# A change to a kernel

A Trainium2 kernel in raw Bass. Each change is traced through the code before it is run; then its result is given, and at the end why.

## The inputs

From the reference program:

~~~python
kernel_name = 'mk_macaron_d2_jaxref_r8_c251b0'
~~~

The reference program's inputs, by name, type and shape:

~~~text
L0_attn_hidden_states: float32 [4, 512, 128]
L0_attn_wq: float32 [128, 1024]
L0_attn_wk: float32 [128, 1024]
L0_attn_wv: float32 [128, 1024]
L0_attn_wo: float32 [1024, 128]
L0_attn_rel_emb: float32 [32, 16]
L0_ffn_W_r: float32 [128, 128]
L0_ffn_W_k: float32 [128, 128]
L0_ffn_W_v: float32 [128, 128]
L0_ffn_mu_r: float32 [128]
L0_ffn_mu_k: float32 [128]
L1_attn_Wz: float32 [128, 128]
L1_attn_bz: float32 [128]
L1_attn_Wh: float32 [128, 128]
L1_attn_bh: float32 [128]
L1_attn_gamma: float32 [128]
L1_attn_beta: float32 [128]
L1_ffn_wqkv: float32 [2, 128, 1536]
L1_ffn_q_scale: float32 [2, 64]
L1_ffn_k_scale: float32 [2, 64]
L1_ffn_wo: float32 [2, 512, 128]
L1_ffn_ln_g: float32 [2, 128]
L1_ffn_ln_b: float32 [2, 128]
L1_ffn_w1: float32 [2, 128, 682]
L1_ffn_b1: float32 [2, 682]
L1_ffn_w2: float32 [2, 341, 128]
L1_ffn_b2: float32 [2, 128]
~~~

## The kernel

This version passes the check below. Parts that the changes do not touch are left out, as marked.

~~~python
from contextlib import ExitStack
import concourse.bass as bass
from concourse import mybir
from concourse.alu_op_type import AluOpType as ALU
F32 = mybir.dt.float32
ACT = mybir.ActivationFunctionType
AX_X = mybir.AxisListType.X
P = 128
D = 128
B, T = 4, 512
NT = T // P
PADT = T + 1
LN_EPS = 1e-5
H5, DK = 16, 64
PAIRS = H5 // 2
BUCKETS = 32
BW = T + (NT - 1) * P
DELTAS = 2 * T
DEPTH, H8, INNER, WIN = 2, 8, 512, 64
KEYS = WIN + P
HID = 341
HIDP = 384
HB = HIDP // P
MASKED = -1.0e30
# ... lines 25 to 29 left out
C_B1 = C_B2 + DEPTH
# ... lines 31 to 33 left out
LA_QK, LA_V, LA_S, LA_PT, LA_O = 0, 2, 3, 5, 7
class Kernel:
    def __init__(self, nc, ctx, dram):
        self.nc, self.ctx, self.dram = nc, ctx, dram
        self.ps = ctx.enter_context(nc.psum_tensor("ps", [P, 8, 512], F32))
# ... lines 39 to 42 left out
        self.centre = self.consts[:, P:2 * P]
        self.average = self.consts[:, 2 * P:3 * P]
        self.mask = self.consts[:, 3 * P:3 * P + KEYS]
        self.rope = self.sb("rope", [P, 4, NT, DK])
        self.vec = self.sb("vec", [P, NVEC + 4])
        self.small_w = self.sb("small_w", [P, 5, P])
        self.arena = self.sb("arena", [P, 44000])
# ... lines 50 to 55 left out
    def sem(self, name):
        return self.ctx.enter_context(self.nc.semaphore(name))
    def shared(self, name):
        if name not in self.shared_sems:
            self.shared_sems[name] = self.sem(name)
        return self.shared_sems[name]
    def carve(self, *shape):
        n = 1
        for s in shape:
            n *= s
        flat = self.arena[:, self.top:self.top + n]
        self.top += n
        assert self.top <= 44000, self.top
        if len(shape) == 1:
            return flat
        names = "abcd"[:len(shape)]
        return flat.rearrange(f"p ({' '.join(names)}) -> p {' '.join(names)}",
                              **{k: v for k, v in zip(names[1:], shape[1:])})
    def vcol(self, c):
        return self.vec[:, c:c + 1]
def wait_apart(k, eng, name, sem, value):
    eng.wait_ge(sem, value)
    eng.sem_inc(k.held[name], 1)
class LayerNorm:
    def __init__(self, k, src, dst, gate, eps=LN_EPS):
        self.k, self.src, self.dst, self.gate, self.eps = k, src, dst, gate, eps
        self.n0 = B * len(k.norms)
        k.norms.append(self)
        self.centred, self.squared, self.variance, self.logged, self.rstd_ready, self.ready = (
            k.shared(f"norm_{n}") for n in ("centred", "squared", "variance", "logged", "rstd", "ready"))
# ... lines 86 to 113 left out
class ChannelMix:
# ... lines 115 to 117 left out
        self.scaled = k.shared("mix_scaled")
        self.mixed = k.shared("mix_mixed")
        self.projected = k.shared("mix_projected")
        self.gated = k.shared("mix_gated")
        self.relued = k.shared("mix_relued")
        self.squared = k.shared("mix_squared")
# ... lines 124 to 134 left out
    def act(self, act):
        k, nc = self.k, self.k.nc
        for b in range(B):
            act.wait_ge(*self.ready(b))
            for j, c in enumerate((C_MUR, C_MUK)):
                nc.scalar.activation(self.mu_h[:, j, b, :], k.y[:, b, 1:PADT], ACT.Copy,
                                     scale=k.vcol(c)).then_inc(self.scaled, 1)
# ... lines 142 to 187 left out
class MinGru:
# ... lines 189 to 191 left out
        self.gated = k.sem(f"{name}_gated")
# ... lines 193 to 212 left out
    def act(self, act):
        k, nc = self.k, self.k.nc
        for b in range(B):
            act.wait_ge(self.projected, 2 * b + 2)
            nc.scalar.activation(self.pos[:, b, :], k.ps[:, 2 * b + 1, :], ACT.Relu, bias=k.vcol(C_BH)).then_inc(self.relued, 1)
            nc.scalar.activation(self.low[:, b, :], k.ps[:, 2 * b + 1, :], ACT.Relu, bias=k.vcol(C_NBH),
                                 scale=-1.0).then_inc(self.relued, 1)
            nc.scalar.activation(self.decay[:, b, :], k.ps[:, 2 * b, :], ACT.Sigmoid, bias=k.vcol(C_NBZ),
                                 scale=-1.0).then_inc(self.gated, 1)
# ... lines 222 to 249 left out
def tiles(a):
    return a.rearrange("p (t c) -> p t c", c=P)
def reversed_tiles(a):
    return tiles(a)[:, :, ::-1]
class T5Attention:
    TILES = 2 * NT
# ... lines 256 to 258 left out
        sem = lambda n: k.sem(f"{name}_{n}")
        self.wq, self.wk, self.wv = k.carve(H5 * DK), k.carve(H5 * DK), k.carve(H5 * DK)
        self.wo = k.carve(PAIRS, P)
# ... lines 262 to 265 left out
        self.bias = k.carve(2, 2, BW)
# ... lines 267 to 286 left out
        self.scored, self.biased, self.exped = sem("scored"), sem("biased"), sem("exped")
# ... lines 288 to 290 left out
        self.done, self.last = self.added, B * PAIRS + 1
    def sp(self, sp):
# ... lines 293 to 303 left out
        rows = d["rel_rows"]
        for h in range(H5):
            shifted = bass.AP(tensor=rows.tensor, offset=h * DELTAS, ap=[[1, P], [1, BW]])
            sp.dma_start(self.bias_all[:, h, :], shifted).then_inc(self.bias_loaded, 16)
    def stage_proj(self, pool, s, pair):
# ... lines 309 to 311 left out
        for n, w in enumerate((self.wq, self.wk, self.wv)):
            last = nc.gpsimd.tensor_copy(self.wp[:, s, n, :], w[:, bass.ds(j * P, P)])
        last.then_inc(self.proj_staged, 1)
    def stage_out(self, pool, s, pair):
# ... lines 316 to 318 left out
        last = nc.gpsimd.tensor_copy(self.bias[:, s, :, :], self.bias_all[:, bass.ds(2 * j, 2), :])
# ... lines 320 to 340 left out
    def pe(self, pe):
        k, nc, ps = self.k, self.k.nc, self.k.ps
# ... lines 343 to 345 left out
        for j in range(2):
            last = nc.tensor.matmul(ps[0:H5, j, :], self.rel, self.onehot[0:BUCKETS, j * 512:(j + 1) * 512], start=True, stop=True)
# ... lines 348 to 355 left out
        def v_proj(s, n, x0):
            pe.wait_ge(self.x0_read, x0)
            for t in range(NT):
                last = nc.tensor.matmul(X0[:, t * P:(t + 1) * P], self.hid[:, s, t * P:(t + 1) * P], self.wp[:, s, 2, :],
                                        start=True, stop=True)
            last.then_inc(self.v_made, 1)
        def score(t, it):
            s, h, qt = t // 8, t % 8 // NT, t % NT
            if t % 8 == 0:
                pe.wait_ge(self.k_read, 2 * it + s + 1)
            pe.wait_ge(self.biased, 16 * it + (1 if t < 3 else t - 1))
            nc.tensor.matmul(ps[:, T5_S + t % 3, :], self.q[h * DK:(h + 1) * DK, s, qt * P:(qt + 1) * P],
                             self.kk[h * DK:(h + 1) * DK, s, :], start=True, stop=True).then_inc(self.scored, 1)
        def turn(t, it):
            pe.wait_ge(self.exped, 16 * it + t + 1)
            pe.wait_ge(self.turn_odd if t % 2 else self.turn_even, 8 * it + t // 2 + 1)
            for c in range(NT):
                last = nc.tensor.transpose(ps[:, T5_PT + t % 2, c * P:(c + 1) * P], self.e[:, t % 3, c * P:(c + 1) * P], k.ident)
            last.then_inc(self.turned, 1)
        def weigh(t, it):
# ... lines 376 to 379 left out
            for c in range(NT):
                last = nc.tensor.matmul(ps[:, T5_O, qt * P + h * DK:qt * P + (h + 1) * DK], self.pt[:, t % 2, c, :],
                                        self.v[:, s, c, h * DK:(h + 1) * DK], start=(c == 0), stop=(c == NT - 1))
            last.then_inc(self.weighted, 1)
        def turn_out(s, it, x0):
            pe.wait_ge(self.normed, 2 * it + s + 2)
            pe.wait_ge(self.x0_read, x0)
            for t in range(NT):
                last = nc.tensor.transpose(X0[:, t * P:(t + 1) * P], self.on[:, t * P:(t + 1) * P], k.ident)
            last.then_inc(self.o_turned, 1)
        def project_out(s, it, x0, kn):
            pe.wait_ge(self.x0_read, x0)
            pe.wait_ge(self.k_read, kn)
            pe.wait_ge(self.out_staged, 2 * it + s + 1)
            nc.tensor.matmul(X1, self.wos[:, s, :], self.ot, start=True, stop=True).then_inc(self.o_made, 1)
# ... lines 395 to 425 left out
    def act(self, act):
        k, nc, ps = self.k, self.k.nc, self.k.ps
# ... lines 428 to 438 left out
        def copy_v(s, n):
            act.wait_ge(self.v_made, n + 1)
            nc.scalar.activation(self.v[:, s, :, :].rearrange("p a b -> p (a b)"), X0, ACT.Copy).then_inc(self.x0_read, 1)
        def exp(t, it):
            act.wait_ge(self.biased, 16 * it + t + 2)
            if t >= 3:
                act.wait_ge(self.turned, 16 * it + t - 2)
            nc.scalar.activation(self.e[:, t % 3, :], self.neg[:, t % 2, :], ACT.Exp, bias=self.nmax[:, t:t + 1], scale=-1.0,
                                 accum_out=self.sums[:, t:t + 1]).then_inc(self.exped, 1)
# ... lines 448 to 451 left out
        def copy_out(n):
            act.wait_ge(self.o_turned, n + 1)
            nc.scalar.activation(reversed_tiles(self.ot), tiles(X0), ACT.Copy).then_inc(self.x0_read, 1)
# ... lines 455 to 476 left out
    def dve(self, dve):
        k, nc, ps = self.k, self.k.nc, self.k.ps
        for sem in (self.biased, self.turn_even, self.normed, self.added):
            dve.sem_inc(sem, 1)
        def add_bias(t, it):
# ... lines 482 to 486 left out
            wait_apart(k, dve, "dve", self.scored, 16 * it + t + 1)
            u = (NT - 1 - qt) * P
            nc.vector.tensor_tensor_reduce(out=self.neg[:, t % 2, :], in0=ps[:, T5_S + t % 3, :], in1=self.bias[:, s, h, u:u + T],
                                           scale=-1.0, scalar=3.0e38, op0=ALU.add, op1=ALU.min,
                                           accum_out=self.nmax[:, t:t + 1]).then_inc(self.biased, 1)
# ... lines 492 to 494 left out
        def normalise(s, it):
# ... lines 496 to 500 left out
            heads = lambda a: a.rearrange("p (t h d) -> p t h d", h=2, d=DK)
            each = r.rearrange("p (h t) -> p t h", h=2).unsqueeze(3).to_broadcast([P, NT, 2, DK])
            nc.vector.tensor_tensor(heads(self.on), heads(ps[:, T5_O, :]), each, ALU.mult).then_inc(self.normed, 1)
        def add_out(s, it):
            dve.wait_ge(self.o_made, 2 * it + s + 1)
            xb = k.x[:, it // 4, :]
            nc.vector.tensor_tensor(xb, ps[:, T5_X1, :], xb, ALU.add).then_inc(self.added, 1)
        with dve.Fori(0, B * PAIRS // 2) as it:
            for t in range(self.BODY):
                add_bias(t, it)
                if t >= 2 and t % 2 == 0:
                    copy_turned(t - 2, it)
                if t == 11:
                    normalise(0, it)
                if t == 13:
                    add_out(0, it)
            copy_turned(14, it)
            normalise(1, it)
            add_out(1, it)
        dve.wait_ge(self.proj_staged, B * PAIRS + 2)
        dve.wait_ge(self.out_staged, B * PAIRS + 1)
class LocalLayers:
    HEADS = 2 * H8
# ... lines 524 to 529 stand in the diff
        self.k, self.ready = k, ready
        name = f"local{use}"
        self.use = use
        sem = lambda n: k.sem(f"{name}_{n}")
        self.wqkv = k.carve(3, INNER)
        self.wo = k.carve(INNER // P, P)
        self.w1 = k.carve(2, HIDP)
        self.w2 = k.carve(HB, P)
        self.scales = k.carve(DEPTH, 2, 2, DK)
        self.lvec = k.carve(3 + 2 * HB)
        self.table = k.carve(4, NT, DK)
        self.h = k.carve(2, P)
        self.raw = k.carve(2, self.HEADS, DK)
        self.sq = k.carve(self.HEADS, DK)
        self.ss = k.carve(2, self.HEADS)
        self.ln = k.carve(2, self.HEADS)
        self.rn = k.carve(2, self.HEADS)
# ... lines 547 to 553 stand in the diff
        self.e = k.carve(4, 2 * P)
        self.sums = k.carve(H8)
        self.rsum = k.carve(H8)
        self.pt = k.carve(2, 2, 2, P)
# ... lines 558 to 572 stand in the diff
        self.cos_made, self.sin_made, self.rotated, self.normed = sem("cos_made"), sem("sin_made"), sem("rotated"), sem("normed")
        self.turned_qk = sem("turned_qk")
        self.half_scored = sem("half_scored")
        self.scored, self.biased, self.exped, self.turned = sem("scored"), sem("biased"), sem("exped"), sem("turned")
# ... lines 577 to 583 stand in the diff
    def is_done(self, b):
        return self.done, B * self.use + b + 1
    def sp(self, sp):
        d = self.k.dram
# ... lines 588 to 599 stand in the diff
        nc.gpsimd.memset(self.e[:, :, 0:WIN], 0.0).then_inc(self.zeroed, 1)
        nc.gpsimd.memset(self.z[:, :, 0:1], 0.0).then_inc(self.zeroed, 1)
        pool.wait_ge(self.zeroed, 2 * self.use + 2)
        def shift(n, l, b, i):
            s = i % 2
            if n is not None:
                wait_apart(k, pool, "pool", self.v_made, self.PROJ * l + n)
            nc.gpsimd.tensor_copy(self.h[0:D // 2, s, :], k.y[0:D // 2, b, 1 + i * P:1 + (i + 1) * P]).then_inc(self.low_made, 1)
            count = n if n is not None else i
# ... lines 609 to 617 stand in the diff
            raw = self.raw[:, i % 2, :, :]
            nc.gpsimd.tensor_tensor(self.sq, raw, raw, ALU.mult).then_inc(self.squared, 1)
        def rotate_cos(n, l, i):
            wait_apart(k, pool, "pool", self.rotated, self.ROT * l + n + 1)
            for a in range(2):
                heads = slice(a * H8, (a + 1) * H8)
                table = self.table[:, 2 * a, i, :].unsqueeze(1).to_broadcast([P, H8, DK])
                last = nc.gpsimd.tensor_tensor(self.cosp[:, heads, :], self.raw[:, i % 2, heads, :], table, ALU.mult)
            last.then_inc(self.cos_made, 1)
# ... lines 627 to 659 stand in the diff
            nc.tensor.matmul(ps[:, LA_QK + 1, :], self.h[:, i % 2, :], self.wqkv[:, 1, :], start=True, stop=True).then_inc(self.qk_made, 1)
        def project_v(n, l, i):
            pe.wait_ge(self.v_read, self.PROJ * l + n + 1)
            nc.tensor.matmul(ps[:, LA_V, :], self.h[:, i % 2, :], self.wqkv[:, 2, :], start=True, stop=True).then_inc(self.v_made, 1)
        def turn_qk(n, use, l, i):
            pe.wait_ge(self.normed, self.ROT * l + n + 1)
            pe.wait_ge(self.qk_read, self.READS * l + use + 1)
            for j in range(self.HEADS // 2):
# ... lines 668 to 689 stand in the diff
            for j in range(2):
                for c in range(0 if i > 0 else 1, 2):
                    e = self.e[:, (2 * hp + j) % 4, c * P:(c + 1) * P]
                    last = nc.tensor.transpose(ps[:, LA_PT + hp % 2, (2 * j + c) * P:(2 * j + c + 1) * P], e, k.ident)
            last.then_inc(self.turned, 1)
        def weigh(hp, m, l, i):
            pe.wait_ge(self.pt_odd if hp % 2 else self.pt_even, 2 * (self.TILES * l + m) + hp // 2 + 2)
            if hp == 0:
                pe.wait_ge(self.attended, self.TILES * l + m + 1)
            for j in range(2):
                h = 2 * hp + j
                out = O[:, h * DK:(h + 1) * DK]
                if i > 0:
                    nc.tensor.matmul(out, self.pt[:, hp % 2, j, 0, :], self.v[:, i - 1, h * DK:(h + 1) * DK], start=True, stop=False)
                last = nc.tensor.matmul(out, self.pt[:, hp % 2, j, 1, :], self.v[:, i, h * DK:(h + 1) * DK], start=(i == 0), stop=True)
            if hp == self.PAIR - 1:
                last.then_inc(self.weighted, 1)
        def turn_out(m, l):
            pe.wait_ge(self.o_normed, self.TILES * l + m + 1)
            for j in range(INNER // P):
                last = nc.tensor.transpose(O[:, j * P:(j + 1) * P], self.on[:, j * P:(j + 1) * P], k.ident)
            last.then_inc(self.o_turned, 1)
        def project_out(m, l):
            pe.wait_ge(self.o_read, self.TILES * l + m + 1)
# ... lines 714 to 734 stand in the diff
            last.then_inc(self.down_made, 1)
        with pe.Fori(0, DEPTH) as l:
            pe.wait_ge(self.attn_loaded, 32 * l + 32)
            project_q(0, 0, l, 0)
            project_k(0, l, 0)
            project_v(0, l, 0)
            project_q(1, 1, l, 1)
            project_k(1, l, 1)
            project_v(1, l, 1)
            turn_qk(0, 2, l, 0)
            with pe.Fori(0, B) as b:
# ... lines 746 to 779 stand in the diff
                up(b, l)
                down(b - 1, l)
            down(B - 1, l)
    def act(self, act):
        k, nc, ps = self.k, self.k.nc, self.k.ps
        QK = ps[:, LA_QK:LA_QK + 2, :].rearrange("p a b -> p (a b)")
        for s in (self.qk_read, self.v_read, self.pt_odd):
            act.sem_inc(s, 1)
        def copy_raw(n, l, i):
            act.wait_ge(self.qk_made, self.PROJ * l + n + 1)
            if not isinstance(n, int):
                act.wait_ge(self.rotated, self.ROT * l + n)
            nc.scalar.activation(self.raw[:, i % 2, :, :].rearrange("p h d -> p (h d)"), QK, ACT.Copy).then_inc(self.qk_read, 1)
        def copy_v(n, l, i):
            act.wait_ge(self.v_made, self.PROJ * l + n + 2)
            nc.scalar.activation(self.v[:, i, :], ps[:, LA_V, :], ACT.Copy).then_inc(self.v_read, 1)
        def invert(n, l, i):
            s = i % 2
            act.wait_ge(self.summed, self.PROJ * l + n + 2)
            nc.scalar.activation(self.ln[:, s, :], self.ss[:, s, :], ACT.Ln, scale=65536.0).then_inc(self.logged, 1)
            act.wait_ge(self.logged, self.ROT * l + n + 1)
# ... lines 801 to 807 stand in the diff
                act.wait_ge(self.biased, H8 * (self.TILES * l + m) + h + 4)
                if hp >= 2 and j == 0:
                    act.wait_ge(self.turned, self.PAIR * (self.TILES * l + m) + hp - 1)
                c = 0 if i > 0 else WIN
                nc.scalar.activation(self.e[:, h % 4, WIN + c:2 * P], self.neg[:, h, c:KEYS], ACT.Exp,
                                     bias=self.nmax[:, h:h + 1], scale=-1.0, accum_out=self.sums[:, h:h + 1]).then_inc(self.exped, 1)
        def copy_turned(hp, m, l, i):
            act.wait_ge(self.turned, self.PAIR * (self.TILES * l + m) + hp + 1)
            c = 0 if i > 0 else 1
            nc.scalar.activation(self.pt[:, hp % 2, :, c:2, :], turned_bank(ps, hp)[:, :, c:2, :], ACT.Copy).then_inc(self.pt_odd, 1)
        def copy_out(m, l):
            act.wait_ge(self.o_turned, self.TILES * l + m + 1)
            nc.scalar.activation(self.ot.rearrange("p a b -> p (a b)"), ps[:, LA_O, :], ACT.Copy).then_inc(self.o_read, 1)
        act.wait_ge(self.zeroed, 2 * self.use + 2)
        with act.Fori(0, DEPTH) as l:
            act.preload_act_table_set("natural_log_exp_and_others")
            copy_raw(0, l, 0)
            copy_v(0, l, 0)
            copy_raw(1, l, 1)
            copy_v(1, l, 1)
            invert(0, l, 0)
            copy_qk(0, l, 0)
            with act.Fori(0, B) as b:
                for i in range(NT):
# ... lines 832 to 872 stand in the diff
            ss = self.ss[:, i % 2, :]
            nc.vector.tensor_reduce(ss, self.sq, AX_X, ALU.add).then_inc(self.steps, 1)
            dve.wait_ge(self.steps, self.PROJ * l + n + 1)
            nc.vector.tensor_scalar(ss, ss, 1e-24, None, ALU.max).then_inc(self.summed, 1)
        def rotate_sin(n, l, i):
            half = DK // 2
            for a in range(2):
                heads = slice(a * H8, (a + 1) * H8)
                for c in range(2):
                    to, frm = slice(c * half, (c + 1) * half), slice((1 - c) * half, (2 - c) * half)
                    table = self.table[:, 2 * a + 1, i, to].unsqueeze(1).to_broadcast([P, H8, half])
                    last = nc.vector.tensor_tensor(self.sinp[:, heads, to], self.raw[:, i % 2, heads, frm], table, ALU.mult)
            last.then_inc(self.sin_made, 1)
        def rotate_add(n, l, i):
            dve.wait_ge(self.cos_made, self.ROT * l + n + 1)
            dve.wait_ge(self.sin_made, self.ROT * l + n + 1)
            flat = lambda a: a.rearrange("p h d -> p (h d)")
            nc.vector.tensor_tensor(flat(self.rot[:, i % 2, :, :]), flat(self.cosp), flat(self.sinp), ALU.add).then_inc(self.rotated, 1)
        def normalise_qk(n, l, i):
            dve.wait_ge(self.rotated, self.ROT * l + n + 2)
            dve.wait_ge(self.inverted, self.ROT * l + n + 1)
            rot = self.rot[:, i % 2, :, :]
            nc.vector.tensor_tensor(rot, rot, self.rn[:, i % 2, :].unsqueeze(2).to_broadcast([P, self.HEADS, DK]),
                                    ALU.mult).then_inc(self.normed, 1)
        def mask(hp, m, l, i):
            wait_apart(k, dve, "dve", self.scored, self.PAIR * (self.TILES * l + m) + hp + 1)
            for j in range(2):
                h = 2 * hp + j
                c = 0 if i > 0 else WIN
                nc.vector.tensor_tensor_reduce(out=self.neg[:, h, c:KEYS], in0=ps[:, LA_S + hp % 2, j * KEYS + c:(j + 1) * KEYS],
                                               in1=k.mask[:, c:KEYS], scale=-1.0, scalar=3.0e38, op0=ALU.add, op1=ALU.min,
                                               accum_out=self.nmax[:, h:h + 1]).then_inc(self.biased, 1)
        def copy_turned(hp, m, l, i):
            dve.wait_ge(self.turned, self.PAIR * (self.TILES * l + m) + hp + 1)
            c = 0 if i > 0 else 1
            nc.vector.tensor_copy(self.pt[:, hp % 2, :, c:2, :], turned_bank(ps, hp)[:, :, c:2, :]).then_inc(self.pt_even, 1)
        def normalise_out(m, l):
            dve.wait_ge(self.exped, H8 * (self.TILES * l + m + 1))
            nc.vector.reciprocal(self.rsum, self.sums).then_inc(self.rsummed, 1)
            dve.wait_ge(self.rsummed, self.TILES * l + m + 1)
            dve.wait_ge(self.weighted, self.TILES * l + m + 1)
            heads = lambda a: a.rearrange("p (h d) -> p h d", d=DK)
            nc.vector.tensor_tensor(heads(self.on), heads(ps[:, LA_O, :]), self.rsum.unsqueeze(2).to_broadcast([P, H8, DK]),
                                    ALU.mult).then_inc(self.o_normed, 1)
        def add_out(m, l, b, i):
# ... lines 918 to 933 stand in the diff
            normalise_qk(0, l, 0)
            sum_squares(1, l, 1)
            with dve.Fori(0, B) as b:
                for i in range(NT):
                    m = NT * b + i
                    args = (m, l, i)
                    nxt = (m + 1, l, (i + 1) % NT)
# ... lines 941 to 968 stand in the diff
    def finish(self, dve, b, l):
        k, nc = self.k, self.k.nc
        dve.wait_ge(self.down_made, B * l + b + 1)
        nc.vector.scalar_tensor_tensor(out=k.y[:, b, 1:PADT], in0=k.ps[:, 6 + b % 2, :], scalar=self.lvec[:, 2:3],
                                       in1=self.z[:, b, 1:PADT], op0=ALU.add, op1=ALU.add).then_inc(self.layer_done, 1)
def turned_bank(ps, hp):
    return ps[:, LA_PT + hp % 2, :].rearrange("p (j c t) -> p j c t", j=2, c=2)
def build(nc, dram):
    with ExitStack() as ctx:
        k = Kernel(nc, ctx, dram)
        x_loaded = [k.sem(f"x_loaded{b}") for b in range(B)]
        prepared = k.sem("prepared")
        stored = k.sem("stored")
        plan = []
        gate = lambda b: (x_loaded[b], 16)
        def norm(gate, base):
            k.top = base
            s = LayerNorm(k, lambda b: k.x[:, b, :], lambda b: k.y[:, b, 1:PADT], gate)
# ... lines 987 to 997 left out
        norm(lambda b: (t5.done, t5.last), t5.staged_to)
# ... lines 999 to 1006 left out
        with nc.Block() as block:
            @block.sync
            def _(sp):
                sp.dma_start(k.consts[:, :], dram["consts"]).then_inc(k.loaded, 16)
# ... lines 1011 to 1053 left out
def buckets_of(np):
    rel = np.arange(-(T - 1), T)
    half = BUCKETS // 2
# ... lines 1057 to 1060 left out
def shape_constants(np):
    ident = np.eye(P, dtype=np.float32)
    average = np.full((P, P), 1.0 / P, np.float32)
    q, c = np.arange(P)[:, None], np.arange(KEYS)[None, :]
    mask = np.where((c >= q) & (c <= q + WIN), 0.0, MASKED).astype(np.float32)
    consts = np.concatenate([ident, ident - average, average, mask], axis=1)
    f = np.float32
    half = np.arange(0, DK, 2, dtype=f)
# ... lines 1069 to 1073 left out
    scale = base[None, :].astype(np.float64) ** power[:, None]
    cos, sin = np.cos(freqs.astype(np.float64)), np.sin(freqs.astype(np.float64))
    two = lambda a, b: np.concatenate([a, b], axis=1)
    tables = [two(cos * scale, cos * scale) * 8.0, two(-sin * scale, sin * scale) * 8.0,
# ... lines 1078 to 1082 left out
def kernel(**inputs):
# ... lines 1084 to 1091 left out
    w1 = a["L1_ffn_w1"].reshape(DEPTH, D, 2, HID)
    vec = np.concatenate([col(a["L0_ffn_mu_r"]), col(a["L0_ffn_mu_k"]), col(a["L1_attn_bz"]), col(a["L1_attn_bh"]),
# ... lines 1094 to 1097 left out
    w2 = np.pad(a["L1_ffn_w2"], [(0, 0), (0, HIDP - HID), (0, 0)])
# ... lines 1099 to 1114 left out
    dram["rel_rows"] = nc.dram_tensor("rel_rows", (H5, DELTAS), F32, kind="Internal").ap()
# ... lines 1116 to 1119 left out
~~~

## The check

Each version is built for the chip and then run in the instruction-level simulator with its race detector on. The run must end, and the outputs must be finite and agree with the reference within bounds. A version can fail by a data race, a semaphore race, a deadlock, NaN or inf, wrong values, a read of memory that it has not written, or a refusal by the build. The simulator fills memory that was never written with NaN and refuses most reads of bytes that still belong to an earlier tile.

## Change 1, to the kernel above

~~~diff
--- before.py
+++ after.py
@@ -524,6 +524,7 @@
     TILES = B * NT
     PROJ = TILES + 2
     ROT = TILES + 1
+    SHIFTS = TILES + 3
     READS = PROJ + ROT
     PAIR = H8 // 2
     def __init__(self, k, use, ready):
@@ -547,7 +548,7 @@
         self.cosp = k.carve(self.HEADS, DK)
         self.sinp = k.carve(self.HEADS, DK)
         self.rot = k.carve(2, self.HEADS, DK)
-        self.qk = k.carve(4, self.HEADS // 2, P)
+        self.qk = k.carve(self.HEADS // 2, T)
         self.v = k.carve(4, INNER)
         self.neg = k.carve(H8, KEYS)
         self.nmax = k.carve(H8)
@@ -558,15 +559,14 @@
         self.on = k.carve(INNER)
         self.ot = k.carve(INNER // P, P)
         self.z = k.carve(B, PADT)
-        self.hs = k.carve(B, T)
         self.fsq = k.carve(B, T)
         self.frs = k.carve(B, T)
         self.hn = k.carve(B, T)
         self.gel = k.carve(HB, T)
         self.hidden = k.carve(2, HB, T)
         self.scales_loaded, self.attn_loaded, self.ffn_loaded = k.shared("local_scales_loaded"), sem("attn_loaded"), sem("ffn_loaded")
-        self.zeroed, self.tabled = k.shared("local_zeroed"), sem("tabled")
-        self.low_made, self.hs_low = sem("low_made"), sem("hs_low")
+        self.zeroed, self.tabled, self.vec_made = k.shared("local_zeroed"), sem("tabled"), sem("vec_made")
+        self.low_made = sem("low_made")
         self.h_made, self.qk_made, self.v_made = sem("h_made"), sem("qk_made"), sem("v_made")
         self.v_read, self.qk_read = sem("v_read"), sem("qk_read")
         self.squared, self.summed, self.logged, self.inverted = sem("squared"), sem("summed"), sem("logged"), sem("inverted")
@@ -577,7 +577,7 @@
         self.pt_even, self.pt_odd = sem("pt_even"), sem("pt_odd")
         self.weighted, self.rsummed, self.o_normed = sem("weighted"), sem("rsummed"), sem("o_normed")
         self.o_turned, self.o_read, self.o_made, self.attended = sem("o_turned"), sem("o_read"), sem("o_made"), sem("attended")
-        self.shifted, self.centred, self.fsquared, self.varied = sem("shifted"), sem("centred"), sem("fsquared"), sem("varied")
+        self.half_centred, self.centred, self.fsquared, self.varied = sem("half_centred"), sem("centred"), sem("fsquared"), sem("varied")
         self.flogged, self.rstd_made, self.xhat, self.scaled = sem("flogged"), sem("rstd_made"), sem("xhat"), sem("scaled")
         self.up_made, self.gelued, self.gated, self.down_made = sem("up_made"), sem("gelued"), sem("gated"), sem("down_made")
         self.layer_done, self.done, self.steps = sem("layer_done"), k.shared("local_done"), sem("steps")
@@ -588,12 +588,17 @@
         sp.wait_ge(*self.ready(B - 1))
         rows = d["scales"].rearrange("l a b d -> (l a b d)")
         sp.dma_start(self.scales.rearrange("p l a b d -> p (l a b d)"), rows.partition_broadcast(P)).then_inc(self.scales_loaded, 16)
-        with sp.Fori(0, DEPTH) as l:
-            wait_apart(self.k, sp, "sp", self.layer_done, B * l + 1)
-            sp.dma_start(self.wqkv.rearrange("p a b -> p (a b)"), d["wqkv"][bass.ds(l, 1), :, :].rearrange("l p n -> p (l n)")).then_inc(self.attn_loaded, 16)
-            sp.dma_start(self.wo, d["wlo"][bass.ds(l, 1), :, :, :].rearrange("l p a b -> p (l a) b")).then_inc(self.attn_loaded, 16)
-            sp.dma_start(self.w1, d["w1"][bass.ds(l, 1), :, :, :].rearrange("l p a b -> p (l a) b")).then_inc(self.ffn_loaded, 16)
-            sp.dma_start(self.w2, d["w2"][bass.ds(l, 1), :, :, :].rearrange("l p a b -> p (l a) b")).then_inc(self.ffn_loaded, 16)
+        def attention_weights(l):
+            sp.dma_start(self.wqkv.rearrange("p a b -> p (a b)"), d["wqkv"][l, :, :]).then_inc(self.attn_loaded, 16)
+            sp.dma_start(self.wo, d["wlo"][l, :, :, :]).then_inc(self.attn_loaded, 16)
+        attention_weights(0)
+        for l in range(DEPTH):
+            sp.wait_ge(self.layer_done, B * l + B)
+            sp.dma_start(self.w1, d["w1"][l, :, :, :]).then_inc(self.ffn_loaded, 16)
+            sp.dma_start(self.w2, d["w2"][l, :, :, :]).then_inc(self.ffn_loaded, 16)
+            if l + 1 < DEPTH:
+                sp.wait_ge(self.attended, self.TILES * (l + 1) + 1)
+                attention_weights(l + 1)
     def pool(self, pool):
         k, nc = self.k, self.k.nc
         pool.wait_ge(*self.ready(B - 1))
@@ -609,9 +614,9 @@
             if n is not None:
                 wait_apart(k, pool, "pool", self.squared, self.PROJ * l + n)
                 wait_apart(k, pool, "pool", self.cos_made, self.ROT * l + n - 1)
-            wait_apart(k, pool, "pool", self.low_made, self.PROJ * l + count + 1)
+            wait_apart(k, pool, "pool", self.low_made, self.SHIFTS * l + count + 1)
             nc.gpsimd.tensor_copy(self.h[D // 2:D, s, :], k.y[D // 2:D, b, i * P:(i + 1) * P]).then_inc(self.h_made, 1)
-            wait_apart(k, pool, "pool", self.h_made, self.PROJ * l + count + 1)
+            wait_apart(k, pool, "pool", self.h_made, self.SHIFTS * l + count + 1)
         def square(n, l, i):
             wait_apart(k, pool, "pool", self.qk_read, self.READS * l + (2 * n + 1 if n is not first else 2))
             wait_apart(k, pool, "pool", self.summed, self.PROJ * l + n + 1)
@@ -627,33 +632,26 @@
         first = 0
         with pool.Fori(0, DEPTH) as l:
             wait_apart(k, pool, "pool", self.layer_done, B * l + 1)
-            wait_apart(k, pool, "pool", self.tabled, 8 * l + 8)
             shift(None, l, 0, 0)
             shift(None, l, 0, 1)
+            wait_apart(k, pool, "pool", self.tabled, 4 * l + 4)
             square(first, l, 0)
             rotate_cos(0, l, 0)
             square(1, l, 1)
+            shift(2, l, 0, 2)
+            wait_apart(k, pool, "pool", self.layer_done, B * l + B)
             with pool.Fori(0, B) as b:
                 for i in range(NT):
                     m = NT * b + i
-                    shift(m + 2, l, b + (i + 2) // NT, (i + 2) % NT)
                     rotate_cos(m + 1, l, (i + 1) % NT)
                     square(m + 2, l, (i + 2) % NT)
-            for b in range(B):
-                wait_apart(k, pool, "pool", self.attended, self.TILES * l + NT * (b + 1) + 1)
-                if b == 0:
-                    wait_apart(k, pool, "pool", self.squared, self.PROJ * l + self.PROJ)
-                    wait_apart(k, pool, "pool", self.cos_made, self.ROT * l + self.ROT)
-                nc.gpsimd.tensor_copy(self.hs[0:D // 2, b, :], self.z[0:D // 2, b, 1:PADT]).then_inc(self.hs_low, 1)
-                wait_apart(k, pool, "pool", self.hs_low, B * l + b + 1)
-                nc.gpsimd.tensor_copy(self.hs[D // 2:D, b, :], self.z[D // 2:D, b, 0:T]).then_inc(self.shifted, 1)
-                wait_apart(k, pool, "pool", self.shifted, B * l + b + 1)
+                    shift(m + 3, l, b + (i + 3) // NT, (i + 3) % NT)
     def pe(self, pe):
         k, nc, ps = self.k, self.k.nc, self.k.ps
         O = ps[:, LA_O, :]
         pe.sem_inc(self.v_made, 1)
         def project_q(n, use, l, i):
-            pe.wait_ge(self.h_made, self.PROJ * l + n + 1)
+            pe.wait_ge(self.h_made, self.SHIFTS * l + n + 1)
             pe.wait_ge(self.qk_read, self.READS * l + use + 1)
             nc.tensor.matmul(ps[:, LA_QK, :], self.h[:, i % 2, :], self.wqkv[:, 0, :], start=True, stop=True)
         def project_k(n, l, i):
@@ -668,22 +666,18 @@
                 pair = self.rot[:, i % 2, 2 * j:2 * j + 2, :].rearrange("p a d -> p (a d)")
                 last = nc.tensor.transpose(ps[:, LA_QK + j // 4, j % 4 * P:(j % 4 + 1) * P], pair, k.ident)
             last.then_inc(self.turned_qk, 1)
-        def score(hp, m, l, i):
-            if hp == 0:
+        def score(hp, j, m, l, i):
+            if hp == 0 and j == 0:
                 pe.wait_ge(self.qk_read, self.READS * l + 2 * m + 4)
-            pe.wait_ge(self.biased, H8 * (self.TILES * l + m) + 2 * hp + 1)
-            for j in range(2):
-                rows = slice(j * DK, (j + 1) * DK)
-                c = j * KEYS
-                bank = ps[:, LA_S + hp % 2, :]
-                q = self.qk[rows, i, hp, :]
-                if i > 0:
-                    nc.tensor.matmul(bank[:, c:c + WIN], q, self.qk[rows, i - 1, self.PAIR + hp, P - WIN:P], start=True, stop=True)
-                last = nc.tensor.matmul(bank[:, c + WIN:c + KEYS], q, self.qk[rows, i, self.PAIR + hp, :], start=True, stop=True)
-                if j == 0:
-                    last.then_inc(self.half_scored, 1)
-                    pe.wait_ge(self.half_scored, self.PAIR * (self.TILES * l + m) + hp + 1)
-            last.then_inc(self.scored, 1)
+            if j == 0:
+                pe.wait_ge(self.biased, H8 * (self.TILES * l + m) + 2 * hp + 1)
+            else:
+                pe.wait_ge(self.half_scored, self.PAIR * (self.TILES * l + m) + hp + 1)
+            rows = slice(j * DK, (j + 1) * DK)
+            c = 0 if i > 0 else WIN
+            nc.tensor.matmul(ps[:, LA_S + hp % 2, j * KEYS + c:(j + 1) * KEYS], self.qk[rows, hp, i * P:(i + 1) * P],
+                             self.qk[rows, self.PAIR + hp, i * P - WIN + c:(i + 1) * P],
+                             start=True, stop=True).then_inc(self.scored if j else self.half_scored, 1)
         def turn(hp, m, l, i):
             pe.wait_ge(self.exped, H8 * (self.TILES * l + m) + 2 * hp + 2)
             pe.wait_ge(self.pt_odd if hp % 2 else self.pt_even, 2 * (self.TILES * l + m) + hp // 2 + 1)
@@ -714,21 +708,32 @@
             for j in range(INNER // P):
                 last = nc.tensor.matmul(O[:, 0:P], self.wo[:, j, :], self.ot[:, j, :], start=(j == 0), stop=(j == INNER // P - 1))
             last.then_inc(self.o_made, 1)
+        def centre_half(b, half, l):
+            rows, cols = ((slice(0, D // 2), slice(1, PADT)), (slice(D // 2, D), slice(0, T)))[half]
+            if half == 1:
+                pe.wait_ge(self.half_centred, B * l + b + 1)
+            nc.tensor.matmul(ps[:, 4 + b, :], k.centre[rows, :], self.z[rows, b, cols], start=(half == 0),
+                             stop=(half == 1)).then_inc(self.centred if half else self.half_centred, 1)
+        def vary(b, l):
+            pe.wait_ge(self.fsquared, B * l + b + 1)
+            nc.tensor.matmul(ps[:, b, :], k.average, self.fsq[:, b, :], start=True, stop=True).then_inc(self.varied, 1)
         def up(b, l):
+            pe.wait_ge(self.scaled, B * l + b + 1)
             for c in range(HB):
+                n = HB * b + c
+                if n == 0:
+                    pe.wait_ge(self.rstd_made, B * l + B)
+                if n >= 2:
+                    pe.wait_ge(self.gated, HB * B * l + n - 1)
                 for a in (1, 0):
-                    if b == 0 and c == 0 and a == 1:
-                        pe.wait_ge(self.xhat, B * l + B)
-                    if c == 0 and a == 1:
-                        pe.wait_ge(self.scaled, B * l + b + 1)
-                    if b > 0:
-                        pe.wait_ge(self.gelued if a else self.gated, HB * (B * l + b - 1) + c + 1)
-                    nc.tensor.matmul(ps[:, 2 * c + a, :], self.w1[:, a, c * P:(c + 1) * P], self.hn[:, b, :],
+                    nc.tensor.matmul(ps[:, 2 * (n % 2) + a, :], self.w1[:, a, c * P:(c + 1) * P], self.hn[:, b, :],
                                      start=True, stop=True).then_inc(self.up_made, 1)
         def down(b, l):
             pe.wait_ge(self.gated, HB * (B * l + b + 1))
-            if b >= 2:
-                pe.wait_ge(self.layer_done, B * l + b)
+            if b < 2:
+                pe.wait_ge(self.xhat, B * l + B)
+            else:
+                pe.wait_ge(self.layer_done, B * (l + 1) + b - 1)
             for c in range(HB):
                 last = nc.tensor.matmul(ps[:, 6 + b % 2, :], self.w2[:, c, :], self.hidden[:, b % 2, c, :],
                                         start=(c == 0), stop=(c == HB - 1))
@@ -746,34 +751,49 @@
                 for i in range(NT):
                     m = NT * b + i
                     args = (m, l, i)
-                    score(0, *args)
-                    score(1, *args)
+                    score(0, 0, *args)
+                    score(1, 0, *args)
+                    score(0, 1, *args)
+                    score(1, 1, *args)
+                    if i > 0:
+                        turn_out(m - 1, l)
                     project_q(m + 2, 2 * m + 3, l, (i + 2) % NT)
+                    if i > 0:
+                        project_out(m - 1, l)
+                    score(2, 0, *args)
+                    turn(0, *args)
+                    score(2, 1, *args)
                     project_k(m + 2, l, (i + 2) % NT)
-                    turn(0, *args)
-                    score(2, *args)
-                    project_v(m + 2, l, (i + 2) % NT)
                     turn(1, *args)
+                    score(3, 0, *args)
                     weigh(0, *args)
-                    score(3, *args)
+                    score(3, 1, *args)
+                    if i < NT - 1:
+                        project_v(m + 2, l, (i + 2) % NT)
                     turn(2, *args)
                     weigh(1, *args)
                     turn(3, *args)
+                    if i < NT - 1:
+                        turn_qk(m + 1, 2 * m + 4, l, (i + 1) % NT)
                     weigh(2, *args)
                     weigh(3, *args)
-                    turn_qk(m + 1, 2 * m + 4, l, (i + 1) % NT)
-                    turn_out(m, l)
-                    project_out(m, l)
+                turn_qk(m + 1, 2 * m + 4, l, 0)
+                turn_out(m, l)
+                project_v(m + 2, l, 1)
+                project_out(m, l)
             pe.wait_ge(self.qk_read, self.READS * l + self.READS + 1)
             pe.wait_ge(self.v_read, self.PROJ * l + self.PROJ + 1)
-            for b in range(B):
-                pe.wait_ge(self.shifted, B * l + b + 1)
-                if b == B - 1:
-                    pe.wait_ge(self.attended, self.TILES * l + self.TILES + 1)
-                nc.tensor.matmul(ps[:, 2 * b, :], k.centre, self.hs[:, b, :], start=True, stop=True).then_inc(self.centred, 1)
-            for b in range(B):
-                pe.wait_ge(self.fsquared, B * l + b + 1)
-                nc.tensor.matmul(ps[:, 2 * b + 1, :], k.average, self.fsq[:, b, :], start=True, stop=True).then_inc(self.varied, 1)
+            pe.wait_ge(self.attended, self.TILES * l + self.TILES + 1)
+            centre_half(0, 0, l)
+            centre_half(1, 0, l)
+            centre_half(0, 1, l)
+            centre_half(1, 1, l)
+            for b in range(2, B):
+                centre_half(b, 0, l)
+                vary(b - 2, l)
+                centre_half(b, 1, l)
+            vary(B - 2, l)
+            vary(B - 1, l)
             pe.wait_ge(self.ffn_loaded, 32 * l + 32)
             up(0, l)
             for b in range(1, B):
@@ -801,7 +821,7 @@
             nc.scalar.activation(self.rn[:, s, :], self.ln[:, s, :], ACT.Exp, scale=-0.5, bias=LN_256).then_inc(self.inverted, 1)
         def copy_qk(n, l, i):
             act.wait_ge(self.turned_qk, self.ROT * l + n + 1)
-            nc.scalar.activation(self.qk[:, i, :, :].rearrange("p h t -> p (h t)"), QK, ACT.Copy).then_inc(self.qk_read, 1)
+            nc.scalar.activation(self.qk[:, :, i * P:(i + 1) * P], tiles(QK), ACT.Copy).then_inc(self.qk_read, 1)
         def exp(hp, m, l, i):
             for j in range(2):
                 h = 2 * hp + j
@@ -832,41 +852,49 @@
                     m = NT * b + i
                     args = (m, l, i)
                     exp(0, *args)
+                    if i > 0:
+                        copy_out(m - 1, l)
+                    exp(1, *args)
                     invert(m + 1, l, (i + 1) % NT)
-                    exp(1, *args)
+                    exp(2, *args)
                     copy_raw(m + 2, l, (i + 2) % NT)
-                    exp(2, *args)
-                    copy_v(m + 2, l, (i + 2) % NT)
                     copy_turned(1, *args)
                     exp(3, *args)
+                    if i < NT - 1:
+                        copy_v(m + 2, l, (i + 2) % NT)
                     copy_turned(3, *args)
                     copy_qk(m + 1, l, (i + 1) % NT)
-                    copy_out(m, l)
-            for b in range(B):
-                act.wait_ge(self.centred, B * l + b + 1)
-                nc.scalar.activation(self.fsq[:, b, :], ps[:, 2 * b, :], ACT.Square).then_inc(self.fsquared, 1)
-            for b in range(B):
-                act.wait_ge(self.varied, B * l + b + 1)
-                nc.scalar.activation(self.frs[:, b, :], ps[:, 2 * b + 1, :], ACT.Ln, bias=LN_EPS).then_inc(self.flogged, 1)
-                act.wait_ge(self.flogged, B * l + b + 1)
-                nc.scalar.activation(self.frs[:, b, :], self.frs[:, b, :], ACT.Exp, scale=-0.5).then_inc(self.rstd_made, 1)
-            for b in range(B):
-                act.wait_ge(self.xhat, B * l + b + 1)
-                nc.scalar.activation(self.hn[:, b, :], self.hn[:, b, :], ACT.Identity, bias=self.lvec[:, 1:2],
-                                     scale=self.lvec[:, 0:1]).then_inc(self.scaled, 1)
+                copy_out(m, l)
+                copy_v(m + 2, l, 1)
+            for b in range(B + 2):
+                if b < B:
+                    act.wait_ge(self.centred, B * l + b + 1)
+                    nc.scalar.activation(self.fsq[:, b, :], ps[:, 4 + b, :], ACT.Square).then_inc(self.fsquared, 1)
+                if 1 <= b < B + 1:
+                    a = b - 1
+                    act.wait_ge(self.varied, B * l + a + 1)
+                    nc.scalar.activation(self.frs[:, a, :], ps[:, a, :], ACT.Ln, bias=LN_EPS).then_inc(self.flogged, 1)
+                    act.wait_ge(self.flogged, B * l + a + 1)
+                    nc.scalar.activation(self.frs[:, a, :], self.frs[:, a, :], ACT.Exp, scale=-0.5).then_inc(self.rstd_made, 1)
+                if b >= 2:
+                    a = b - 2
+                    act.wait_ge(self.xhat, B * l + a + 1)
+                    nc.scalar.activation(self.hn[:, a, :], self.hn[:, a, :], ACT.Identity, bias=self.lvec[:, 1:2],
+                                         scale=self.lvec[:, 0:1]).then_inc(self.scaled, 1)
             for b in range(B):
                 for c in range(HB):
                     act.wait_ge(self.up_made, 2 * HB * (B * l + b) + 2 * c + 1)
                     if b > 0:
                         act.wait_ge(self.gated, HB * (B * l + b - 1) + c + 1)
-                    nc.scalar.activation(self.gel[:, c, :], ps[:, 2 * c + 1, :], ACT.Gelu,
+                    nc.scalar.activation(self.gel[:, c, :], ps[:, 2 * ((HB * b + c) % 2) + 1, :], ACT.Gelu,
                                          bias=self.lvec[:, 3 + HB + c:4 + HB + c]).then_inc(self.gelued, 1)
     def dve(self, dve):
         k, nc, ps = self.k, self.k.nc, self.k.ps
         dve.wait_ge(*self.ready(B - 1))
         dve.wait_ge(self.scales_loaded, 16 * self.use + 16)
         dve.sem_inc(self.biased, 3)
-        for s in (self.pt_even, self.attended, self.layer_done, self.rotated, self.summed):
+        dve.sem_inc(self.layer_done, B)
+        for s in (self.pt_even, self.attended, self.rotated, self.summed):
             dve.sem_inc(s, 1)
         def sum_squares(n, l, i):
             dve.wait_ge(self.squared, self.PROJ * l + n + 1)
@@ -918,16 +946,19 @@
             dve.wait_ge(self.o_made, self.TILES * l + m + 1)
             cols = slice(1 + i * P, 1 + (i + 1) * P)
             nc.vector.tensor_tensor(self.z[:, b, cols], ps[:, LA_O, 0:P], k.y[:, b, cols], ALU.add).then_inc(self.attended, 1)
-        with dve.Fori(0, DEPTH) as l:
-            wait_apart(k, dve, "dve", self.layer_done, B * l + 1)
+        def tables(l):
             for a in range(2):
                 for s in range(2):
                     scale = self.scales[:, bass.ds(l, 1), a, s, :].to_broadcast([P, NT, DK])
                     nc.vector.tensor_tensor(self.table[:, 2 * a + s, :, :], k.rope[:, 2 * a + s, :, :], scale, ALU.mult).then_inc(self.tabled, 1)
+        tables(dve.snap(0))
+        with dve.Fori(0, DEPTH) as l:
+            wait_apart(k, dve, "dve", self.layer_done, B * l + B)
             for c, src in enumerate((C_LNG, C_LNB, C_B2)):
-                nc.vector.tensor_copy(self.lvec[:, c:c + 1], k.vec[:, bass.ds(l + src, 1)]).then_inc(self.tabled, 1)
-            nc.vector.tensor_copy(self.lvec[:, 3:3 + 2 * HB], k.vec[:, bass.ds(2 * HB * l + C_B1, 2 * HB)]).then_inc(self.tabled, 1)
-            dve.wait_ge(self.tabled, 8 * l + 8)
+                nc.vector.tensor_copy(self.lvec[:, c:c + 1], k.vec[:, bass.ds(l + src, 1)]).then_inc(self.vec_made, 1)
+            nc.vector.tensor_copy(self.lvec[:, 3:3 + 2 * HB], k.vec[:, bass.ds(2 * HB * l + C_B1, 2 * HB)]).then_inc(self.vec_made, 1)
+            dve.wait_ge(self.vec_made, 4 * l + 4)
+            dve.wait_ge(self.tabled, 4 * l + 4)
             sum_squares(0, l, 0)
             rotate_sin(0, l, 0)
             rotate_add(0, l, 0)
@@ -941,28 +972,32 @@
                     mask(0, *args)
                     mask(1, *args)
                     rotate_sin(*nxt)
+                    if i > 0:
+                        add_out(m - 1, l, b, i - 1)
+                    mask(2, *args)
                     copy_turned(0, *args)
-                    mask(2, *args)
                     rotate_add(*nxt)
+                    normalise_qk(*nxt)
                     mask(3, *args)
                     copy_turned(2, *args)
-                    normalise_qk(*nxt)
                     sum_squares(m + 2, l, (i + 2) % NT)
                     normalise_out(m, l)
-                    add_out(m, l, b, i)
+                add_out(m, l, b, NT - 1)
+            dve.wait_ge(self.cos_made, self.ROT * l + self.ROT)
+            tables((l + 1) % DEPTH)
             for b in range(B):
                 dve.wait_ge(self.rstd_made, B * l + b + 1)
-                nc.vector.tensor_tensor(self.hn[:, b, :], ps[:, 2 * b, :], self.frs[:, b, :], ALU.mult).then_inc(self.xhat, 1)
+                nc.vector.tensor_tensor(self.hn[:, b, :], ps[:, 4 + b, :], self.frs[:, b, :], ALU.mult).then_inc(self.xhat, 1)
             for b in range(B):
                 for c in range(HB):
                     dve.wait_ge(self.up_made, 2 * HB * (B * l + b) + 2 * c + 2)
                     dve.wait_ge(self.gelued, HB * (B * l + b) + c + 1)
-                    nc.vector.scalar_tensor_tensor(out=self.hidden[:, b % 2, c, :], in0=ps[:, 2 * c, :], scalar=self.lvec[:, 3 + c:4 + c],
+                    nc.vector.scalar_tensor_tensor(out=self.hidden[:, b % 2, c, :], in0=ps[:, 2 * ((HB * b + c) % 2), :], scalar=self.lvec[:, 3 + c:4 + c],
                                                    in1=self.gel[:, c, :], op0=ALU.add, op1=ALU.mult).then_inc(self.gated, 1)
                 if b >= 1:
                     self.finish(dve, b - 1, l)
             self.finish(dve, B - 1, l)
-        dve.wait_ge(self.layer_done, B * DEPTH + 1)
+        dve.wait_ge(self.layer_done, B * DEPTH + B)
         for b in range(B):
             nc.vector.scalar_tensor_tensor(out=k.x[:, b, :], in0=k.y[:, b, 1:PADT], scalar=0.5, in1=k.x[:, b, :],
                                            op0=ALU.mult, op1=ALU.add).then_inc(self.done, 1)
~~~

### Trace

1. The hunks in order.
- Constants: `SHIFTS = TILES + 3` = 19. PROJ is 18, ROT 17, READS 35.
- Carves: `qk` becomes [8, 512] (4096 words, as before); `hs` goes.
- Semaphores: `vec_made` and `half_centred` are new; `hs_low` and `shifted` go.
- SP: a Python loop; attention weights prefetched after `attended`.
- Pool: one extra shift per layer, new `tabled` counts, the `hs` copies removed.
- PE: split `score`, `centre_half` on banks 4-7, `vary` on 0-3, `up` on 0-3, reordered tile body.
- ACT: `copy_qk` layout, pipelined FFN norm, new Gelu bank.
- DVE: `layer_done` starts at 4, `tables` prefetched, `add_out` one tile later.

2. SP counts. For l=0, `sp.wait_ge(self.layer_done, B * l + B)` wants 4, given by `dve.sem_inc(self.layer_done, B)`. Then `attended` must reach 17, that is 1 + 16 `add_out`s. Are wqkv and wo free then? PE issues `project_v(m + 2, l, 1)` for n=17 before `project_out(m, l)`, and the skill's TensorE page states that matmuls complete in program order. So `o_made` 16, and with it `attended` 17, follows the last reads of both. For l=1 `layer_done` 8 follows the fourth `finish`, after the last reads of w1 and w2. Both 64-counts are reached.

3. Tables. `tabled` reads 4, 8, 12 after successive `tables` calls; Pool and DVE want 4 and 8. Layer 1's table is overwritten only after `dve.wait_ge(self.cos_made, self.ROT * l + self.ROT)`, and `rotate_add(16)` already waited on `sin_made`. `(l + 1) % DEPTH` gives 1, then 0. `vec_made` wants 4 and 8, and gets them.

4. Shifts per layer: two primed, `shift(2)`, sixteen in the loop, 19 = SHIFTS. Slot reuse: shift n wants `v_made` ≥ 18l+n. With one seed, `project_v(n-2)` brings it to exactly that. n=2 needs `project_v(0)`; n=18 needs `project_v(16)`. The `squared` wait at m is m+3, with squares through m+2 issued just before; `cos_made` m+2 likewise. No cycle.

5. Does the extra shift leave the buffer? At b=3, i=1,2,3 it reads `y` row 4, tiles 0, 1, 2; the old code read row 4 tiles 0 and 1. The allocation and fill of `y` are left out. No matmul reads n=18 (`project_q` stops at n=17), so its value cannot reach an output.

6. Is shift 18 of layer 1 ordered before a later stage's use of those bytes? PE waits on `h_made` only to 19l+18, and the `cos_made` wait covers `rotate_cos(16)`, which comes before it. Only Pool's own `wait_apart` covers it. Whether a later stage carves over `h`, and on which engine, is in lines left out; this remains an open risk rather than a shown race.

7. `score`. For i>0 the rhs is `i * P - WIN` to `(i + 1) * P`, 192 columns; for i=0, c=64 gives 0 to 128. `copy_qk` writes eight 128-column blocks at tile i, which matches. The output is at most 384 columns of one bank.

8. Row tiles: j=0 uses rows 0-63 and j=1 rows 64-127 of `qk`, and both write the same bank. The skill's PSUM page says that different row tiles must not write one bank together. Each j=1 waits `half_scored` ≥ 4(16l+m)+hp+1, and order (0,0),(1,0),(0,1),(1,1) gives 1 and 2 first. Banks 3 and 4 are each held apart.

9. Bank reuse by `score`: `biased` starts at 3. hp=0 at m wants 8m+1, met by `mask(2, m-1)`; hp=1 wants 8m+3, after `mask(3, m-1)`; hp=2 wants 8m+5, after both halves of `mask(0, m)`. Correct for each bank.

10. Tile body, trip m=1. PE issues scores 0 and 1, then `turn_out(0)` needs `normalise_out(0)`, which DVE finished at the end of its previous trip. ACT does `exp(0)`, then `copy_out(0)`; `project_out(0)` follows. DVE's `add_out(0)` comes after `mask(1)`, whose `scored` precedes `turn_out` on PE. `weigh(0)` waits `attended` ≥ 2, which `add_out(0)` gives, so bank 7 is free. It also needs DVE `copy_turned(0)`, after `mask(2)`; `score(2,1)` is already issued.

11. Same trip, remainder. `normalise_qk(2)` sits before `mask(3)`; it needs `invert(2)`, which ACT places after `exp(1)`. `turn_qk(2)` wants `qk_read` 2m+5 = 7: seed 1, three primed copies, two from m=0, and `copy_raw(3)` make 7. `project_v(3)` wants `v_read` 4, from `copy_v(2)` in the previous trip. ACT's `copy_v` precedes `copy_turned(3)`, and PE's `project_v` precedes `turn(2)`.

12. Batch end, m=3. PE: `turn_qk(4)`, `turn_out(3)`, `project_v(5)`, `project_out(3)`. ACT: `copy_qk(4)`, `copy_out(3)`, `copy_v(5)`. DVE: `add_out(3)` after `normalise_out(3)`. No circular wait. `v` tile 1 was last read by `weigh` at i=2.

13. FFN norm operands. `z` column 0 was zeroed by Pool, which waits `zeroed` before the shifts PE consumes. `attended` 17 covers the rest. Half 0 takes rows 0-63 at columns 1-512, half 1 rows 64-127 at 0-511, the old `hs`. `start=(half == 0)` then accumulation into one bank; `half_centred` separates the row tiles.

14. FFN banks. Banks 4-7 are free after `attended` (masks precede `add_out` on DVE; `weigh(3)` waited for `copy_turned(3)`). Banks 0-2 have the `qk_read` 36 and `v_read` 19 waits. ACT at trip 2 needs centred 3, behind `vary(0)`, which needs only `fsquared` 1. Trip 3 is similar.

15. `up`: n=0 waits all `rstd_made`, so the Ln reads of banks 0-3 are over. n=2 waits `gated` 1; n=11 waits 10. `down` b=0,1 wait all `xhat`, freeing 6 and 7; b=2 at l=0 wants `layer_done` 5, from `finish(0)`. DVE runs `finish(0)` after block 1, and PE issues `down(0)` before `up(2)`.

16. Layer 1 start: Pool needs `layer_done` 5 for row 0 and 8 before the loop; both are reached without Pool. PE's project into banks 0-2 follows `down(3)`, which waited for all `gated`.

17. Weighing: no printed line gives a failure. The least certain item is the unconsumed shift 18, as a data race with a later arena owner. The riskiest sharing, two row tiles in one bank, is closed by `half_scored` and `half_centred`. The forecast is a pass, held moderately.

Verdict before the run: it passes the check (chance of passing: 60 in 100).

### Result

The version failed with a data race.

~~~text
RaceCondition: Single-core race (core 0)
WRITE(arena) without proper synchronization with prior op WRITE(arena) which is Pool instruction #396, but this WRITE is only synchronized with Pool instructions through #395.
Prior Instruction I-593 :  PL TensorCopy out=[dt.float32@arena_set+4745:[[44000, 64], [1, 128]]] in=[dt.float32@y_set:R[Pool_tmp_598][[2565, 64], [1, 128]]]  update:S[local0_low_made]++1
Current Instruction I-1786 : ACT Activation out=[dt.float32@arena_set+4608:[[44000, 128], [1, 512]]] in=[dt.float32@ps_set+1536:[[4096, 128], [1, 512]], dt.float32@vec_set+27:[[28, 128], [1, 1]], -1, 0] func=ActivationFunctionType.Relu  update:S[gru_relued]++1
~~~

## Trying a fix

Step 6 found this: Pool #396, I-593, is shift 18's low copy into `h` slot 0, at 1536+512+768+384+512+9+1024 = 4745. I-1786 writes 4608 to 5119, ordered only through #395. PE must count all `SHIFTS` in `h_made`, covering both halves before any later stage.

~~~diff
--- before.py
+++ after.py
@@ -784,4 +784,5 @@
             pe.wait_ge(self.qk_read, self.READS * l + self.READS + 1)
             pe.wait_ge(self.v_read, self.PROJ * l + self.PROJ + 1)
+            pe.wait_ge(self.h_made, self.SHIFTS * l + self.SHIFTS)
             pe.wait_ge(self.attended, self.TILES * l + self.TILES + 1)
             centre_half(0, 0, l)
~~~

PE now waits for `h_made` 19l+19 before the first `centre_half`, so `down_made`, `layer_done`, `done` and later PE work follow both halves of shift 18. No cycle arises: shift 18 wants `v_made` 18l+18, met by `project_v(16)`, `squared` 18l+18 and `cos_made` 17l+17, all produced without that wait. Space is unchanged. The remaining risk is a second fault, in later stages or numbers, hidden by the early stop. Chance of passing: 85 in 100.

The patched version passed the check.

The pass confirms that PE's `h_made` wait closes this race, and that the early stop had hidden no second fault that the check finds; the patched version was not run on a chip. It cures the fault and keeps the extra shift, but gives up overlap of shift 18 with the FFN norm in both layers, though layer 0's is already ordered by layer 1's `project_q`. "PE must count all `SHIFTS`" is too strong: DVE could wait for 38 before `done`, provided that the later stage's writes are gated on `done`; those gates are partly in lines left out.

## Why change 1 failed

A write that nobody reads still has to be ordered before the next owner's write to the same bytes. That follows from the message and from the Trainium skill's overview: engines run independently, and unsynchronised access to one memory is a real hazard. Before the change the last shift was n=17, which PE read, and the later `hs` copies were waited for through `shifted`. A chip could be harmed if Pool lagged through the whole FFN, which is improbable (not run).

The trace in hindsight. Step 6 reached the exact place and then set it aside as an open risk. Step 17 named it as the least certain item and still forecast a pass, in effect assuming that no later stage writes those bytes first.

The printed code pointed the other way. `carve` cuts every stage from one `arena`, and `norm` sets `k.top = base`, so words are likely to be reused. The stage's exit is `done`, incremented by DVE after `dve.wait_ge(self.layer_done, B * DEPTH + B)`, and step 16 itself noted that both `layer_done` counts are "reached without Pool". Joining these gives a last Pool write that the exit does not cover.

Step 5 correctly found that the value of n=18 cannot reach an output, but that settles only the values. The patched version puts Pool's last shift back before the exit, through PE.

To carry over. When a change adds a prefetch whose last trip nobody consumes, in an arena that later stages reuse, check that the next owner's first write to those bytes is ordered after that last unread write, for example through the stage's exit semaphore, and not only after the reads that matter.
